# A change to a kernel

A Trainium2 kernel in Tile. Each change is traced through the code before it is run; then its result is given, and at the end why.

## The inputs

The reference program's inputs, by name, type and shape:

~~~text
L0_attn_x: float32 [16, 256, 128]
L0_attn_Wq: float32 [128, 128]
L0_attn_Wk: float32 [128, 128]
L0_attn_Wv: float32 [128, 128]
L0_attn_Wbeta: float32 [64, 128]
L0_attn_bbeta: float32 [64]
L0_attn_Wmix: float32 [64, 128]
L0_attn_bmix: float32 [64]
L0_attn_Wout: float32 [128, 128]
L0_attn_bout: float32 [128]
L0_attn_ln_g: float32 [128]
L0_attn_ln_b: float32 [128]
L0_ffn_Wr: float32 [8, 128]
L0_ffn_W1: float32 [8, 128, 512]
L0_ffn_b1: float32 [8, 512]
L0_ffn_W2: float32 [8, 512, 128]
L0_ffn_b2: float32 [8, 128]
L0_ffn_fw1: float32 [128, 512]
L0_ffn_fb1: float32 [512]
L0_ffn_fw2: float32 [512, 128]
L0_ffn_fb2: float32 [128]
L1_attn_decay: float32 [16]
L1_attn_Wq: float32 [128, 128]
L1_attn_Wv: float32 [128, 128]
L1_attn_Wg: float32 [128, 128]
L1_attn_Wo: float32 [128, 128]
L1_attn_ln_gamma: float32 [128]
L1_attn_ln_beta: float32 [128]
L1_ffn_wqkv: float32 [2, 128, 1536]
L1_ffn_q_scale: float32 [2, 64]
L1_ffn_k_scale: float32 [2, 64]
L1_ffn_wo: float32 [2, 512, 128]
L1_ffn_ln_g: float32 [2, 128]
L1_ffn_ln_b: float32 [2, 128]
L1_ffn_w1: float32 [2, 128, 682]
L1_ffn_b1: float32 [2, 682]
L1_ffn_w2: float32 [2, 341, 128]
L1_ffn_b2: float32 [2, 128]
~~~

## The kernel

This version passes the check below. Parts that the changes do not touch are left out, as marked.

~~~python
from contextlib import ExitStack
import numpy as np
import concourse.bass as bass
import concourse.tile as tile
from concourse import mybir
from concourse._compat import with_exitstack
F32 = mybir.dt.float32
BF16 = mybir.dt.bfloat16
U32 = mybir.dt.uint32
I32 = mybir.dt.int32
AF = mybir.ActivationFunctionType
ALU = mybir.AluOpType
AX = mybir.AxisListType
PSUM = bass.MemoryType.PSUM
P = 128
BATCH = 16
SEQ = 256
D = 128
TOK = BATCH * SEQ
NT = TOK // P
BW = 512
NB = TOK // BW
LN_EPS = 1e-5
NH0, HD0 = 32, 4
BMIN, BMAX = 0.85, 0.9995
DEN_EPS = 1e-6
NE = 8
INTER = 512
NIC = INTER // P
CAP = max(int(1.25 * (TOK * 2 / NE)), 4)
SLOTS = NE * CAP
NOWHERE = 2 * SLOTS
NH1, HD1 = 16, 8
DEPTH = 2
HEADS, DH = 8, 64
WIN = 64
INNER = HEADS * DH
HID = int(D * 4 * 2 / 3)
QK_SCALE = 8.0
NEG = -1e30
FCH = [(0, 128), (128, 128), (256, HID - 256)]
def _layout():
    at, n = {}, 0
    for name, width in (
        ("ident", P), ("sel", 4 * P), ("blk", NH0), ("rep4", P), ("cos", SEQ), ("sin", SEQ),
        ("behind", P), ("rep8", P), ("xpos", 4 * 2 * DH), ("desc", NE),
    ):
        at[name] = (n, width)
        n += width
    return at, n
def _tables():
    f4 = np.float32
    at, n = _layout()
    c = np.zeros((P, n), f4)
    def put(name, a):
        lo, width = at[name]
        c[: a.shape[0], lo : lo + width] = a
    put("ident", np.eye(P, dtype=f4))
    p = np.arange(P)
    own = p[:, None] % NH0 == p[None, :] // HD0
    put("sel", np.concatenate([(own & (p[:, None] // NH0 == j)) for j in range(4)], 1).astype(f4))
    put("blk", (p[:, None] // HD0 == np.arange(NH0)[None, :]).astype(f4))
    put("behind", -(p[:, None] > p[None, :]).astype(f4))
    put("rep4", (np.arange(NH0)[:, None] == p[None, :] % NH0).astype(f4))
    put("rep8", (np.arange(NH1)[:, None] == p[None, :] // HD1).astype(f4))
    half = HD0 // 2
    inv = (f4(1.0) / f4(10000.0) ** (np.arange(half, dtype=f4) / f4(half))).astype(f4)
    ang = (np.arange(SEQ, dtype=f4)[:, None] * inv[None, :]).astype(f4)
    cos, sin = np.cos(ang).astype(f4), np.sin(ang).astype(f4)
    dim = p % HD0
    put("cos", cos[:, dim % half].T)
    put("sin", (np.where(dim < half, f4(-1.0), f4(1.0))[None, :] * sin[:, dim % half]).T)
    hi = np.arange(0, DH, 2, dtype=f4)
    inv = (f4(1.0) / f4(10000.0) ** (hi / f4(DH))).astype(f4)
    t = np.arange(SEQ, dtype=f4)
    fr = (t[:, None] * inv[None, :]).astype(f4)
    fr = np.concatenate([fr, fr], 1)
    base = ((hi + f4(0.4 * DH)) / f4(1.4 * DH)).astype(f4)
    power = ((t - f4(SEQ // 2)) / f4(WIN // 2)).astype(f4)
    scale = (base[None, :] ** power[:, None]).astype(f4)
    scale = np.concatenate([scale, scale], 1)
    cos, sin = np.cos(fr).astype(f4), np.sin(fr).astype(f4)
    sin = np.concatenate([-sin[:, : DH // 2], sin[:, DH // 2 :]], 1)
    tab = np.stack([cos * scale * f4(QK_SCALE), sin * scale * f4(QK_SCALE), cos / scale, sin / scale])
    put("xpos", tab.reshape(4, 2, P, DH).transpose(2, 0, 1, 3).reshape(P, -1).astype(f4))
    put("desc", np.tile(np.arange(NE, 0, -1, dtype=f4), (P, 1)))
    return c
def _masks():
    import ml_dtypes
    p = np.arange(P)[:, None]
    j0 = np.arange(P)[None, :]
    i = p % WIN
    m1 = np.where((j0 >= i) & (j0 <= i + WIN), 0.0, NEG)
    m0 = np.where((p < WIN) & (j0 < WIN), NEG, m1)
    a = np.concatenate([np.eye(P)] + 4 * [m0] + 4 * [m1], 1)
    return a.astype(ml_dtypes.bfloat16)
@with_exitstack
def tile_kernel(ctx: ExitStack, tc: tile.TileContext, i: dict, out: bass.AP, last: int = 4):
    nc = tc.nc
    pe, dve, act, pool = nc.tensor, nc.vector, nc.scalar, nc.gpsimd
    def mm(o, lhsT, rhs, start=True, stop=True):
        pe.matmul(o, lhsT, rhs, start=start, stop=stop)
    const = ctx.enter_context(tc.tile_pool(name="const", bufs=1))
    small = ctx.enter_context(tc.tile_pool(name="small", bufs=2))
    moe = ExitStack()
    mw = moe.enter_context(tc.tile_pool(name="b_w", bufs=1, side="right"))
    first = ExitStack()
    aw = first.enter_context(tc.tile_pool(name="a_w", bufs=1))
    at, ncf = _layout()
    na, nb = at["sel"][0], at["behind"][0]
    cf = [
        (0, const.tile([P, na], F32, name="cf")),
        (na, aw.tile([P, nb - na], F32, name="cfa")),
        (nb, mw.tile([P, ncf - nb], F32, name="cfb")),
    ]
    x = const.tile([P, NT, D], F32, name="x")
    xin = i["L0_attn_x"].rearrange("b (a p) d -> p (b a) d", p=P)
    nc.sync.dma_start(out=x[:, 0:4, :], in_=xin[:, 0:4, :])
    for lo, t in cf:
        act.dma_start(out=t, in_=i["consts"][:, lo : lo + t.shape[1]])
    def con(name, rows=P):
        lo, width = at[name]
        at0, t = [g for g in cf if g[0] <= lo][-1]
        return t[:rows, lo - at0 : lo - at0 + width]
    ident = con("ident")
    def load_square(name, rows=P):
        t = (aw if name.startswith("L0_attn") else mw).tile([rows, D], F32, name="n_" + name)
        nc.sync.dma_start(out=t, in_=i[name])
        return t
    nat = {n: load_square(n) for n in ("L0_attn_Wq", "L0_attn_Wk", "L0_attn_Wv")}
    nat["L0_attn_Wbeta"] = load_square("L0_attn_Wbeta", 2 * NH0)
    nat["L0_attn_Wmix"] = load_square("L0_attn_Wmix", 2 * NH0)
    nat["L0_attn_Wout"] = load_square("L0_attn_Wout")
    for g in range(1, NB):
        nc.sync.dma_start(out=x[:, 4 * g : 4 * g + 4, :], in_=xin[:, 4 * g : 4 * g + 4, :])
    bm = aw.tile([NH0, 2, 2], F32, name="bm")
    act.dma_start(out=bm[:, 0, :], in_=i["L0_attn_bbeta"].rearrange("(h m) -> h m", m=2))
    act.dma_start(out=bm[:, 1, :], in_=i["L0_attn_bmix"].rearrange("(h m) -> h m", m=2))
    bout = aw.tile([1, D], F32, name="bout")
    act.dma_start(out=bout, in_=i["L0_attn_bout"].unsqueeze(0))
    g0 = aw.tile([P, D], F32, name="g0")
    act.dma_start(out=g0, in_=i["L0_attn_ln_g"].partition_broadcast(P))
    b0 = aw.tile([P, D], F32, name="b0")
    act.dma_start(out=b0, in_=i["L0_attn_ln_b"].partition_broadcast(P))
    nat["L0_ffn_Wr"] = load_square("L0_ffn_Wr", NE)
    fw1 = mw.tile([P, INTER], F32, name="fw1")
    nc.sync.dma_start(out=fw1, in_=i["L0_ffn_fw1"])
    fw2 = mw.tile([P, NIC, D], F32, name="fw2")
    nc.sync.dma_start(out=fw2, in_=i["L0_ffn_fw2"].rearrange("(c p) d -> p c d", p=P))
    w1 = mw.tile([P, NE, INTER], F32, name="w1")
    w2 = mw.tile([P, NE, NIC, D], F32, name="w2")
# ... lines 152 to 154 left out
    brow = mw.tile([(NE + 1) * NIC, P], F32, name="brow")
    act.dma_start(out=brow[0 : NE * NIC, :], in_=i["L0_ffn_b1"].rearrange("e (c p) -> (e c) p", p=P))
    act.dma_start(out=brow[NE * NIC :, :], in_=i["L0_ffn_fb1"].rearrange("(c p) -> c p", p=P))
    b2row = mw.tile([NE + 1, D], F32, name="b2row")
    act.dma_start(out=b2row[0:NE, :], in_=i["L0_ffn_b2"])
    act.dma_start(out=b2row[NE : NE + 1, :], in_=i["L0_ffn_fb2"].unsqueeze(0))
    for n in ("L1_attn_Wq", "L1_attn_Wv", "L1_attn_Wg", "L1_attn_Wo"):
        nat[n] = load_square(n)
    dec = mw.tile([NH1, 1], F32, name="dec")
    act.dma_start(out=dec, in_=i["L1_attn_decay"].unsqueeze(1))
    NV = 2 + 8 * DEPTH
    vrow = mw.tile([NV, P], F32, name="vrow")
    pool.memset(vrow, 0.0)
    act.dma_start(out=vrow[0:1, :], in_=i["L1_attn_ln_gamma"].unsqueeze(0))
    act.dma_start(out=vrow[1:2, :], in_=i["L1_attn_ln_beta"].unsqueeze(0))
    for l in range(DEPTH):
        r = 2 + 8 * l
# ... lines 172 to 180 left out
    eps = const.tile([P, 1], F32, name="eps")
    pool.memset(eps, LN_EPS)
    deneps = const.tile([P, 1], F32, name="deneps")
    pool.memset(deneps, DEN_EPS)
    halfc = const.tile([P, 1], F32, name="halfc")
    pool.memset(halfc, 0.5)
    ones = const.tile([P, P], F32, name="ones")
    pool.memset(ones, 1.0)
    xs = tc.dram_tile([SLOTS, D], F32, name="xs")
    ys = tc.dram_tile([SLOTS, D], F32, name="ys")
    zeros = mw.tile([P, 8 * D], F32, name="zeros")
# ... lines 192 to 196 left out
    def stats(mv, n, *parts):
        st = small.tile([P, len(parts), 6], F32, tag="bnst", name="bnst", bufs=4)
        for q, a in enumerate(parts):
            dve.bn_stats(st[:, q, :], a)
        dve.bn_aggr(mv[:, n, :], st.rearrange("p a b -> p (a b)"))
    def rstd(mv, n=NT):
        r = small.tile([P, n], F32, tag="rstd", name="rstd")
        act.activation(r, mv[:, :, 1], AF.Sqrt, bias=eps)
        dve.reciprocal(r, r)
        return r
    def normalize(eng, o, a, mv, r, n):
        eng.tensor_scalar(o, a, mv[:, n, 0:1], r[:, n : n + 1], ALU.subtract, ALU.mult)
    def transposed(ps, name, n=P):
        t = ps.tile([P, BW], F32, tag="tr", name="wtr")
        pe.transpose(t[:, :n], nat[name], ident[:n, :n])
        return t[:, :n]
    with ExitStack() as c:
        ap = c.enter_context(tc.tile_pool(name="a_big", bufs=1))
        wk = c.enter_context(tc.tile_pool(name="a_wk", bufs=2))
        pp = c.enter_context(tc.tile_pool(name="a_pp", bufs=3, space=PSUM))
        pb = c.enter_context(tc.tile_pool(name="a_pb", bufs=2, space=PSUM))
        pz = c.enter_context(tc.tile_pool(name="a_pz", bufs=1, space=PSUM))
        py = c.enter_context(tc.tile_pool(name="a_py", bufs=1, space=PSUM))
        po = c.enter_context(tc.tile_pool(name="a_po", bufs=1, space=PSUM))
        wt = {}
        def new_w(name, n=P):
            wt[name] = ap.tile([P, n], F32, name="w_" + name)
            return wt[name]
        def turned(name, n=P):
            t = pp.tile([P, BW], F32, tag="pp", name="wtr")
            pe.transpose(t[:, :n], nat[name], ident[:n, :n])
            return t[:, :n]
        for name, key in (("L0_attn_Wk", "k"), ("L0_attn_Wq", "q")):
# ... lines 230 to 235 left out
        wz = ap.tile([P, 3, NH0], F32, name="wz")
        t = turned("L0_attn_Wbeta", 2 * NH0).rearrange("p (h m) -> p m h", m=2)
        act.copy(wz[:, 0:2, :], t)
        t = turned("L0_attn_Wmix", 2 * NH0)
        mixw = ap.tile([P, NH0, 2], F32, name="mixw")
        act.copy(mixw.rearrange("p h m -> p (h m)"), t)
        dve.tensor_tensor(wz[:, 2, :], mixw[:, :, 0], mixw[:, :, 1], ALU.subtract)
        t = turned("L0_attn_Wv").rearrange("p (h c) -> p h c", c=HD0)
        for cc in range(HD0):
            dve.tensor_copy(
                new_w(f"v{cc}").rearrange("p (h d) -> p h d", d=HD0),
                t[:, :, cc : cc + 1].to_broadcast([P, NH0, HD0]),
            )
        dh = ap.tile([P, D], F32, name="dh")
        dve.tensor_copy(
            dh.rearrange("p (c h) -> p c h", c=HD0), nat["L0_attn_Wout"].rearrange("p (h c) -> p c h", c=HD0)
        )
        nat["dh"] = dh
        act.copy(new_w("o"), turned("dh"))
        bd = ap.tile([NH0, 3], F32, name="bd")
        dve.tensor_copy(bd[:, 0:2], bm[:, 0, :])
        dve.tensor_tensor(bd[:, 2:3], bm[:, 1, 0:1], bm[:, 1, 1:2], ALU.subtract)
        t = pp.tile([P, BW], F32, tag="pp", name="btr")
        mm(t[:, 0:3], con("rep4", NH0), bd)
        bcol = ap.tile([P, 3], F32, name="bcol")
        dve.tensor_scalar(bcol, t[:, 0:3], 0.5, None, ALU.mult)
        seqs = lambda a: a.rearrange("p (s t) -> p s t", t=SEQ)
        cosb = con("cos").unsqueeze(1).to_broadcast([P, 2, SEQ])
        sinb = con("sin").unsqueeze(1).to_broadcast([P, 2, SEQ])
        sel = con("sel").rearrange("p (j q) -> p j q", j=4)
        blk = con("blk")
        quarter = lambda j: slice(j * NH0, (j + 1) * NH0)
        js = lambda j: slice(j * P, (j + 1) * P)
        def wtile(tag, bufs=2):
            return wk.tile([P, BW], F32, tag=tag, name=tag, bufs=bufs)
        def bank(name):
            return pp.tile([P, BW], F32, tag="pp", name=name)
        class Spread:
            def __init__(self):
                self.mv = wk.tile([P, 8, 2], F32, tag="mv", name="mv", bufs=3)
                self.lo, self.hi = 8, 0
            def take(self, at, *parts):
                stats(self.mv, at, *parts)
                self.lo, self.hi = min(self.lo, at), max(self.hi, at + 1)
            def sqrt(self):
                self.rs = wk.tile([P, 8], F32, tag="rs", name="rs", bufs=3)
                self.nm = wk.tile([P, 8], F32, tag="nm", name="nm", bufs=3)
                self.w = slice(self.lo, self.hi)
                act.activation(self.rs[:, self.w], self.mv[:, self.w, 1], AF.Sqrt, bias=eps)
            def scales(self):
                w = self.w
                dve.reciprocal(self.rs[:, w], self.rs[:, w])
                dve.scalar_tensor_tensor(self.nm[:, w], self.mv[:, w, 0], -1.0, self.rs[:, w], ALU.mult, ALU.mult)
            def row(self, o, a, at):
                act.activation(o, a, AF.Identity, bias=self.nm[:, at : at + 1], scale=self.rs[:, at : at + 1])
        class Linear:
            def __init__(self, b):
                self.b = b
                self.f, self.rope, self.v, self.kv, self.s = {}, {}, {}, {}, {}
            def measure_x(self, sp):
                for j in range(4):
                    sp.take(4 + j, x[:, 4 * self.b + j, :])
            def rows_x(self, sp):
                self.h = wtile("h", 2)
                for j in range(4):
                    sp.row(self.h[:, js(j)], x[:, 4 * self.b + j, :], 4 + j)
            def turn(self):
                pt = bank("ht")
                for j in range(4):
                    pe.transpose(pt[:, js(j)], self.h[:, js(j)], ident)
                self.hT = wtile("hT", 4)
                act.copy(self.hT, pt)
            def proj(self, w):
                o = bank("pp")
                mm(o, wt[w], self.hT)
                return o
            def rotate(self, key):
                ps, pr = self.proj(key), self.proj(key + "r")
                t1, t2 = wtile("t1"), wtile("t2")
                dve.tensor_tensor(seqs(t1), seqs(ps), cosb, ALU.mult)
                dve.tensor_tensor(seqs(t2), seqs(pr), sinb, ALU.mult)
                pool.tensor_tensor(t1, t1, t2, ALU.add)
                self.rope[key] = t1
            def raised(self, key):
                e = self.f[key] = wtile("phi" + key, 2)
                act.activation(e, self.rope[key], AF.Relu, scale=-1.0)
                act.activation(e, e, AF.Exp, scale=-1.0)
            def feature(self, key):
                e = self.f[key]
                dve.scalar_tensor_tensor(e, self.rope[key], 0.0, e, ALU.max, ALU.add)
            def gates(self):
                z = pz.tile([P, BW], F32, tag="pz", name="z")
                for m in range(3):
                    for j in range(4):
                        mm(z[quarter(j), js(m)], wz[:, m, :], self.hT[:, js(j)])
                self.bt = wk.tile([P, 2, P], F32, tag="bt", name="bt")
                th = wk.tile([P, P], F32, tag="th", name="th")
                for m in range(3):
                    act.activation(self.bt[:, m, :] if m < 2 else th, z[:, js(m)], AF.Tanh, bias=bcol[:, m : m + 1], scale=0.5)
                act.activation(self.bt, self.bt, AF.Identity, bias=halfc, scale=0.5)
                self.mx = wk.tile([P, 2, P], F32, tag="mx", name="mx")
                for m in range(2):
                    act.activation(self.mx[:, m, :], th, AF.Identity, bias=halfc, scale=0.5 if m == 0 else -0.5)
            def clip(self):
                dve.tensor_scalar(self.bt, self.bt, BMIN, BMAX, ALU.max, ALU.min)
                for j in (0, 2):
                    pool.memset(self.bt[quarter(j), :, 0:1], 0.0)
            def spread_beta(self, m):
                if m == 0:
                    self.beta = []
                t = pb.tile([P, BW], F32, tag="pb", name="beta")
                for j in range(4):
                    mm(t[:, js(j)], sel[:, j, :], self.bt[:, m, :])
                self.beta.append(t)
            def value(self, cc):
                self.v[cc] = self.proj(f"v{cc}")
            def weigh(self, cc):
                self.kv[cc] = wtile(f"kv{cc}")
                dve.tensor_tensor(self.kv[cc], self.f["k"], self.v[cc], ALU.mult)
            def scan(self, m, cc):
                s = self.s[m, cc] = wtile("s", 8)
                a = self.f["k"] if cc == HD0 else self.kv[cc]
                dve.tensor_tensor_scan(s, self.beta[m], a, 0.0, ALU.mult, ALU.add)
            def product(self, m, cc):
                s = self.s[m, cc]
                pool.tensor_tensor(s, s, self.f["q"] if cc == HD0 else self.q[m], ALU.mult)
            def den(self):
                t = pz.tile([P, BW], F32, tag="pz", name="den")
                for m in range(2):
                    for j in range(4):
                        mm(t[quarter(j), js(m)], blk, self.s[m, HD0][:, js(j)])
                self.rd = wk.tile([P, 2, P], F32, tag="rd", name="rd")
                act.activation(self.rd.rearrange("p m t -> p (m t)"), t[:, 0 : 2 * P], AF.Identity, bias=deneps)
            def share(self):
                dve.reciprocal(self.rd, self.rd)
                pool.tensor_tensor(self.rd, self.rd, self.mx, ALU.mult)
            def query(self, m):
                if m == 0:
                    self.q = []
                t = bank("r")
                for j in range(4):
                    mm(t[:, js(j)], sel[:, j, :], self.rd[:, m, :])
                q = wtile(f"q{m}")
                dve.tensor_tensor(q, self.f["q"], t, ALU.mult)
                self.q.append(q)
            def add(self, m, cc):
                if m == 0 and cc == 0:
                    self.y = py.tile([P, BW], F32, tag="py", name="y")
                mm(self.y[quarter(cc), :], blk, self.s[m, cc], start=m == 0, stop=m == 1)
            def gather(self):
                self.ys = wtile("ys")
                act.copy(self.ys, self.y)
            def project(self):
                self.z = po.tile([P, BW], F32, tag="po", name="po")
                for j in range(4):
                    mm(self.z[:, js(j)], self.hT[:, js(j)], ident, stop=False)
                    mm(self.z[:, js(j)], ones[0:1, :], bout, start=False, stop=False)
                    mm(self.z[:, js(j)], self.ys[:, js(j)], wt["o"], start=False)
            def measure_z(self, sp):
                for j in range(4):
                    sp.take(j, self.z[:, js(j)])
            def rows_z(self, sp):
                self.o = wk.tile([P, 4, D], F32, tag="o", name="o")
                for j in range(4):
                    sp.row(self.o[:, j, :], self.z[:, js(j)], j)
            def close(self):
                xb = x[:, 4 * self.b : 4 * self.b + 4, :]
                wide = lambda a: a.unsqueeze(1).to_broadcast([P, 4, D])
                pool.tensor_tensor(self.o, self.o, wide(g0), ALU.mult)
                pool.tensor_tensor(xb, xb, wide(b0), ALU.add)
                pool.tensor_tensor(xb, xb, self.o, ALU.add)
        blocks = [Linear(b) for b in range(NB)]
        with tc.manual_schedule():
            for t in range(-2, NB + 1):
                def do(ahead, step, *a):
                    if 0 <= t + ahead < NB:
                        getattr(blocks[t + ahead], step)(*a)
                sp = Spread()
                do(-1, "gather")
                do(0, "scan", 0, HD0)
                do(0, "scan", 1, HD0)
                do(0, "product", 0, HD0)
                do(0, "product", 1, HD0)
                do(-1, "project")
                do(2, "measure_x", sp)
                do(-1, "measure_z", sp)
                sp.sqrt()
                do(1, "rotate", "k")
                do(0, "den")
                do(1, "rotate", "q")
                sp.scales()
                do(1, "gates")
                do(0, "scan", 0, 0)
                do(0, "scan", 0, 1)
                do(0, "share")
                do(-1, "rows_z", sp)
                do(1, "raised", "k")
                do(1, "raised", "q")
                do(2, "rows_x", sp)
                do(0, "scan", 0, 2)
                do(1, "clip")
                do(0, "scan", 0, 3)
                do(-1, "close")
                do(0, "query", 0)
                do(0, "query", 1)
                do(2, "turn")
                do(1, "feature", "k")
                do(1, "feature", "q")
                do(1, "spread_beta", 0)
                do(1, "value", 0)
                for cc in range(HD0):
                    do(0, "product", 0, cc)
                    do(0, "add", 0, cc)
                for cc in range(HD0):
                    do(0, "scan", 1, cc)
                    do(1, "weigh", cc)
                    do(0, "product", 1, cc)
                    do(1, "value", cc + 1) if cc + 1 < HD0 else do(1, "spread_beta", 1)
                    do(0, "add", 1, cc - 1) if cc else None
                do(0, "add", 1, HD0 - 1)
    first.close()
    dw = ctx.enter_context(tc.tile_pool(name="d_w", bufs=1))
    wqkv = dw.tile([P, DEPTH, 3 * INNER], F32, name="wqkv")
    nc.sync.dma_start(out=wqkv, in_=i["L1_ffn_wqkv"].rearrange("l p o -> p l o"))
    wo = dw.tile([P, DEPTH, INNER // P, D], F32, name="wo")
    fa = dw.tile([P, DEPTH, 2 * HID], F32, name="fa")
    nc.sync.dma_start(out=fa, in_=i["L1_ffn_w1"].rearrange("l p o -> p l o"))
    fb = dw.tile([P, DEPTH, 3, D], F32, name="fb")
# ... lines 464 to 467 left out
    fb2 = dw.tile([P, DEPTH, D], F32, name="fb2")
    for l in range(DEPTH):
        act.dma_start(out=fb2[:, l, :], in_=i["L1_ffn_b2"][l].partition_broadcast(P))
    qks = dw.tile([P, DEPTH, 2, DH], F32, name="qks")
# ... lines 472 to 474 left out
    maskb = dw.tile([P, P + 8 * P], BF16, name="maskb")
    act.dma_start(out=maskb, in_=i["masks"])
    with ExitStack() as c:
        ap = c.enter_context(tc.tile_pool(name="b_big", bufs=1))
        wk = c.enter_context(tc.tile_pool(name="b_wk", bufs=2))
        tr = c.enter_context(tc.tile_pool(name="b_tr", bufs=2, space=PSUM))
        ph = c.enter_context(tc.tile_pool(name="b_ph", bufs=4, space=PSUM))
        py = c.enter_context(tc.tile_pool(name="b_py", bufs=2, space=PSUM))
        wr = ap.tile([P, NE], F32, name="wr")
        act.copy(wr, transposed(tr, "L0_ffn_Wr", NE))
        nb1 = (NE + 1) * NIC
        t = tr.tile([P, BW], F32, tag="tr", name="b1t")
        pe.transpose(t[:, :nb1], brow, ident[:nb1, :nb1])
        b1c = ap.tile([P, nb1], F32, name="b1c")
        act.copy(b1c, t[:, :nb1])
        cols = dw.tile([P, NV], F32, name="cols")
        t = tr.tile([P, BW], F32, tag="tr", name="vt")
        pe.transpose(t[:, :NV], vrow, ident[:NV, :NV])
        act.copy(cols, t[:, :NV])
        cw = {}
        for key in ("q", "v", "g", "o"):
            cw[key] = dw.tile([P, P], F32, name="c_" + key)
# ... lines 497 to 499 left out
        t = tr.tile([P, BW], F32, tag="tr", name="dt")
        mm(t[:, 0:1], con("rep8", NH1), dec)
        lamc = dw.tile([P, 1], F32, name="lamc")
        dve.tensor_copy(lamc, t[:, 0:1])
        lam = dw.tile([P, 2, SEQ], F32, name="lam")
# ... lines 505 to 512 left out
        for l in range(DEPTH):
            tb = dw.tile([P, 4, 2, DH], F32, name=f"tabs{l}")
# ... lines 515 to 524 left out
        mv = ap.tile([P, NT, 2], F32, name="mv")
# ... lines 526 to 528 left out
        hT = ap.tile([P, NT, P], F32, name="hT")
        hn = ap.tile([P, NT, D], F32, name="hn")
        lg = ap.tile([P, NT, NE], F32, name="lg")
        for b in range(NB):
            pt = tr.tile([P, BW], F32, tag="tr", name="ht")
# ... lines 534 to 538 left out
            pl = tr.tile([P, BW], F32, tag="tr", name="pl")
# ... lines 540 to 542 left out
        def ffn(src, width, wa, bias0, wb, use):
            hid = wk.tile([P, NIC, BW], F32, tag="hid", name="hid")
            for ci in range(NIC):
                t = ph.tile([P, BW], F32, tag="ph", name="ph")
# ... lines 547 to 550 left out
            t = py.tile([P, BW], F32, tag="py", name="py")
# ... lines 552 to 556 left out
        def rt(tag, shape=S3, dtype=F32):
            return ap.tile(shape, dtype, name="r_" + tag)
        def bc(a):
            return a.unsqueeze(2).to_broadcast(S3)
# ... lines 561 to 588 left out
        for e in range(NE):
            el = wk.tile([P, NT], F32, tag="el", name="el")
            dve.tensor_tensor(el, match[:, :, e], ok, ALU.mult)
            pos = tr.tile([P, BW], F32, tag="tr", name="pos")
            mm(pos[:, 0:NT], con("behind"), el)
            mm(pos[:, NT : 2 * NT], ones, el)
            run = wk.tile([P, NT], F32, tag="run", name="run")
            dve.tensor_tensor_scan(run, ones[:, 0:NT], pos[:, NT : 2 * NT], 0.0, ALU.mult, ALU.add)
            dve.tensor_tensor(run, run, pos[:, 0:NT], ALU.add)
            over = wk.tile([P, NT], F32, tag="over", name="over")
# ... lines 599 to 605 left out
        for k in range(2):
# ... lines 607 to 612 left out
            idx = dw.tile([P, NT], U32, name=f"outof{k}")
# ... lines 614 to 627 left out
        sh = [dw.tile([P, NT], F32, name=f"share{k}") for k in range(2)]
# ... lines 629 to 637 left out
        for b in range(NB):
            tw = tr.tile([P, BW], F32, tag="tr", name="wT")
            for j in range(4):
                pe.transpose(tw[: NE + 1, j * P : (j + 1) * P], w9[:, 4 * b + j, :], ident)
            wT = wk.tile([NE + 1, BW], F32, tag="wT", name="wT")
            act.copy(wT, tw[: NE + 1, :])
            t2 = tr.tile([P, BW], F32, tag="tr", name="bw")
# ... lines 645 to 648 left out
            def add_fallback(t, b=b):
                for j in range(4):
                    n = 4 * b + j
                    dve.scalar_tensor_tensor(
                        x[:, n, :], t[:, j * P : (j + 1) * P], w9[:, n, NE : NE + 1], x[:, n, :], ALU.mult, ALU.add
                    )
            ffn(hT[:, 4 * b : 4 * b + 4, :].rearrange("p n t -> p (n t)"), BW, fw1, NE * NIC, fw2, add_fallback)
        for e in range(NE):
            for lo in range(0, CAP, BW):
                width = min(BW, CAP - lo)
                rows = slice(e * CAP + lo, e * CAP + lo + width)
                xe = wk.tile([P, 4, D], F32, tag="xe", name="xe", bufs=4)
# ... lines 661 to 663 left out
                pt = tr.tile([P, BW], F32, tag="tr", name="et")
                for j in range(width // P):
                    pe.transpose(pt[:, j * P : (j + 1) * P], xe[:, j, :], ident)
                xT = wk.tile([P, BW], F32, tag="xT", name="xT", bufs=3)
                dve.tensor_copy(xT[:, :width], pt[:, :width])
                def keep(t, rows=rows, width=width):
                    ye = wk.tile([P, BW], F32, tag="ye", name="ye", bufs=3)
                    dve.tensor_copy(ye[:, :width], t)
                    nc.sync.dma_start(
                        out=ys[rows, :].rearrange("(j p) d -> p j d", p=P),
                        in_=ye[:, :width].rearrange("p (j d) -> p j d", d=D),
                    )
                ffn(xT[:, :width], width, w1[:, e, :], e * NIC, w2[:, e, :, :], keep)
    moe.close()
    with ExitStack() as c:
        ap = c.enter_context(tc.tile_pool(name="d_big", bufs=1))
        wk = c.enter_context(tc.tile_pool(name="d_wk", bufs=2))
        pm = c.enter_context(tc.tile_pool(name="d_pm", bufs=4, space=PSUM))
        pq = c.enter_context(tc.tile_pool(name="d_pq", bufs=2, space=PSUM))
        pS = c.enter_context(tc.tile_pool(name="d_ps", bufs=2, space=PSUM))
        def bank():
            return pm.tile([P, BW], F32, tag="pm", name="pm")
        def bank2():
            return pq.tile([P, BW], F32, tag="pq", name="pq")
        def powered(o, a, lo, first):
            dve.tensor_scalar(o, a, lo, None, first)
            pool.tensor_tensor(o, o, mhalf.to_broadcast(list(o.shape)), ALU.pow)
        mhalf = ap.tile([P, 1], F32, name="mhalf")
        pool.memset(mhalf, -0.5)
        u = ap.tile([P, NT, D], F32, name="u")
        mv = ap.tile([P, NT, 2], F32, name="mv")
        rs = ap.tile([P, NT], F32, name="rs")
        up = ap.tile([P, NT, DH], F32, name="up")
# ... lines 697 to 701 left out
        hTs, kTs, vs_, sums, norms = {}, {}, {}, {}, {}
        magic = ap.tile([P, 1], F32, name="magic")
        pool.memset(magic, float(0x5F3759DF))
        class Tile:
            def __init__(self, l, n):
                self.l, self.n, self.a = l, n, n % 2
            def project(self):
                l, n, a = self.l, self.n, self.a
                b, j = n // 4, n % 4
                if j == 0:
                    sums[l, b] = wk.tile([P, 4 * 2 * HEADS], F32, tag="ss", name="ss")
                self.rot = rot = wk.tile([P, 2, INNER], F32, tag="rot", name="rot", bufs=6)
                ss = sums[l, b].rearrange("p (j k h) -> p j k h", j=4, k=2)
                for k in (1, 0):
                    ps = bank2()
                    mm(ps, hTs[l, b][:, j * P : (j + 1) * P], wqkv[:, l, k * INNER : (k + 1) * INNER])
                    sq = wk.tile([P, INNER], F32, tag="sq", name="sq")
                    act.activation(sq, ps, AF.Square)
                    t2 = wk.tile([P, INNER], F32, tag="t2", name="t2", bufs=3)
                    act.copy(t2, ps)
                    wide = lambda a: a.unsqueeze(1).to_broadcast([P, HEADS, DH])
                    dve.tensor_tensor(heads(rot[:, k, :]), heads(ps), wide(tabs[l][:, 2 * k, a, :]), ALU.mult)
                    dve.tensor_reduce(ss[:, j, k, :], heads(sq), AX.X, ALU.add)
                    pool.tensor_tensor(heads(t2), heads(t2), wide(tabs[l][:, 2 * k + 1, a, :]), ALU.mult)
                    halves = lambda a: a.rearrange("p (h z d) -> p h z d", z=2, d=H2)
                    pool.tensor_tensor(halves(rot[:, k, :]), halves(rot[:, k, :]), halves(t2)[:, :, ::-1, :], ALU.add)
            def root(self):
# ... lines 729 to 732 left out
                y = wk.tile([P, n], F32, tag="rn", name="rn")
                t = wk.tile([P, n], F32, tag="nt", name="nt", bufs=1)
# ... lines 735 to 743 left out
            def values(self):
                l, n, a = self.l, self.n, self.a
                ps = bank()
                mm(ps, hTs[l, n // 4][:, n % 4 * P : (n % 4 + 1) * P], wqkv[:, l, 2 * INNER : 3 * INNER])
                v = wk.tile([P, HEADS, DH + 1], F32, tag="v", name="v", bufs=5)
                pool.memset(v[:, :, DH : DH + 1], 1.0)
                act.copy(v[:, :, 0:DH], heads(ps))
                vs = wk.tile([P, HEADS, DH + 1], F32, tag="vs", name="vs", bufs=4)
                before = vs_[l, n - 1][1] if a else v
                nc.sync.dma_start(out=vs[DH:P], in_=v[0:DH])
                nc.sync.dma_start(out=vs[0:DH], in_=before[DH:P])
                vs_[l, n] = (vs, v)
            def unit(self):
                for k in (1, 0):
                    ro = heads(self.rot[:, k, :])
                    rn = norms[self.l, self.n // 4][:, self.n % 4, k, :].unsqueeze(2).to_broadcast([P, HEADS, DH])
                    pool.tensor_tensor(ro, ro, rn, ALU.mult)
            def turn(self):
                l, n, a = self.l, self.n, self.a
                if a == 0:
                    kTs[l, n] = wk.tile([P, HEADS // 2, SEQ], F32, tag="kT", name="kT")
                self.kT = kTs[l, n - a]
                self.qT = wk.tile([P, HEADS // 2, P], F32, tag="qT", name="qT")
                for k in (1, 0):
                    ps = bank()
                    for hp in range(HEADS // 2):
                        pe.transpose(ps[:, hp * P : (hp + 1) * P], self.rot[:, k, hp * P : (hp + 1) * P], ident)
                    o = self.kT[:, :, a * P : (a + 1) * P] if k else self.qT
                    (dve.tensor_copy if k == 0 and n % 4 in (2, 3) else act.copy)(o, ps.rearrange("p (h t) -> p h t", t=P))
            def scores(self):
# ... lines 774 to 776 left out
                for q in range(2):
                    S.append(pS.tile([P, 4, P], F32, tag="S", name="S"))
# ... lines 779 to 791 left out
            def lower(self):
                ng = wk.tile([P, 2, 4], F32, tag="ng", name="ng", bufs=3)
                self.ex = ex = wk.tile([P, 2, 4, P], F32, tag="ex", name="ex")
                for q in range(2):
                    dve.tensor_reduce(ng[:, q, :], self.S[q], AX.X, ALU.max, negate=True)
                    dve.tensor_tensor(ex[:, q], self.S[q], ng[:, q, :].unsqueeze(2).to_broadcast([P, 4, P]), ALU.add)
            def raised(self):
                for q in range(2):
                    act.activation(self.ex[:, q], self.ex[:, q], AF.Exp)
            def flip(self):
                self.pT = []
                for q in range(2):
                    ps = bank()
                    for hp in range(4):
                        pe.transpose(ps[:, hp * P : (hp + 1) * P], self.ex[:, q, hp, :], ident)
                    t = wk.tile([P, 4, P], F32, tag=f"pT{q}", name="pT")
                    act.copy(t.rearrange("p h t -> p (h t)"), ps)
                    self.pT.append(t)
            def finish(self):
                l, n = self.l, self.n
                self.o = o = wk.tile([P, 4, 2, DH], F32, tag="o", name="o")
# ... lines 813 to 818 left out
                rc = wk.tile([P, 2, 4, 1], F32, tag="rc", name="rc", bufs=3)
# ... lines 820 to 822 left out
            def back(self):
                ps = bank()
                for ci in range(INNER // P):
                    pe.transpose(ps[:, ci * P : (ci + 1) * P], self.o[:, ci].rearrange("p q d -> p (q d)"), ident)
                self.oT = wk.tile([P, INNER], F32, tag="oT", name="oT")
                act.copy(self.oT, ps)
            def outward(self):
                l, n = self.l, self.n
                ps = bank()
                for ci in range(INNER // P):
                    mm(ps[:, :D], self.oT[:, ci * P : (ci + 1) * P], wo[:, l, ci, :], start=ci == 0, stop=ci == INNER // P - 1)
                dve.tensor_tensor(u[:, n, :], u[:, n, :], ps[:, :D], ALU.add)
                if n % 2:
                    q = n // 2
                    nc.sync.dma_start(out=upv[1:113, q], in_=uv[0:112, q, :, DH:D])
                    nc.sync.dma_start(out=upv[113:128, q], in_=uv[112:127, q, :, DH:D])
                    nc.sync.dma_start(out=upv[0:1, q, 1, :], in_=uv[127:128, q, 0, DH:D])
        def columns(l, b):
            pt = bank()
            for j in range(4):
                pe.transpose(pt[:, j * P : (j + 1) * P], u[:, 4 * b + j, :], ident)
            hTs[l, b] = hT = wk.tile([P, BW], F32, tag="hT", name="hT")
            act.copy(hT[0:DH, :], pt[0:DH, :])
            hs = hT[DH:P, :].rearrange("p (s t) -> p s t", t=SEQ)
            ps = pt[DH:P, :].rearrange("p (s t) -> p s t", t=SEQ)
            pool.memset(hs[:, :, 0:1], 0.0)
            act.copy(hs[:, :, 1:SEQ], ps[:, :, 0 : SEQ - 1])
        class Row:
            def __init__(self, n):
                self.n = n
            def fetch(self):
                self.g = []
                for k in range(2):
                    g = wk.tile([P, D], F32, tag="g", name="g", bufs=4)
                    pool.indirect_dma_start(
                        out=g, out_offset=None,
                        in_=ys, in_offset=bass.IndirectOffsetOnAxis(ap=outof[k][:, self.n : self.n + 1], axis=0),
                        bounds_check=SLOTS - 1, oob_is_err=False,
                    )
                    self.g.append(g)
            def add(self):
                for k in range(2):
                    dve.scalar_tensor_tensor(
                        x[:, self.n, :], self.g[k], sh[k][:, self.n : self.n + 1], x[:, self.n, :], ALU.mult, ALU.add
                    )
        class Decay:
            def __init__(self, b):
                self.b, self.ns = b, range(4 * b, 4 * b + 4)
                self.bs = slice(4 * b, 4 * b + 4)
            def spread(self, src):
                self.mv = wk.tile([P, 4, 2], F32, tag="cmv", name="cmv", bufs=4)
                self.rs = wk.tile([P, 4], F32, tag="crs", name="crs", bufs=4)
                for j in range(4):
                    stats(self.mv, j, src(j))
                powered(self.rs, self.mv[:, :, 1], LN_EPS, ALU.add)
            def rows(self, src, dst):
                nm = wk.tile([P, 4], F32, tag="cnm", name="cnm", bufs=4)
                dve.scalar_tensor_tensor(nm, self.mv[:, :, 0], -1.0, self.rs, ALU.mult, ALU.mult)
                for j in range(4):
                    act.activation(dst(j), src(j), AF.Identity, bias=nm[:, j : j + 1], scale=self.rs[:, j : j + 1])
            def x_row(self, j):
                return x[:, self.ns[j], :]
            def y_row(self, j):
                return self.y[:, j * P : (j + 1) * P]
            def u_row(self, j):
                return u[:, self.ns[j], :]
            def measure_x(self):
                self.spread(self.x_row)
            def rows_x(self):
                self.y = wk.tile([P, BW], F32, tag="cy", name="cy")
                self.rows(self.x_row, self.y_row)
            def turn_x(self):
                pt = bank()
                for j in range(4):
                    pe.transpose(pt[:, j * P : (j + 1) * P], self.y_row(j), ident)
                self.cT = wk.tile([P, BW], F32, tag="cT", name="cT", bufs=1)
                act.copy(self.cT, pt)
            def decay(self):
                ps = {}
                for key in ("v", "g", "q"):
                    ps[key] = bank()
                    mm(ps[key], cw[key], self.cT)
                st = self.st = wk.tile([P, BW], F32, tag="st", name="st")
                dve.tensor_tensor_scan(st, lamf, ps["v"], 0.0, ALU.mult, ALU.add)
                self.gate = wk.tile([P, BW], F32, tag="gate", name="gate", bufs=1)
                act.activation(self.gate, ps["g"], AF.Tanh, scale=0.5)
                dve.scalar_tensor_tensor(self.gate, self.gate, 1.0, ps["g"], ALU.add, ALU.mult)
                dve.tensor_tensor(st, st, ps["q"], ALU.mult)
            def turn_y(self):
                pt = bank()
                for j in range(4):
                    pe.transpose(pt[:, j * P : (j + 1) * P], self.st[:, j * P : (j + 1) * P], ident)
                self.y = wk.tile([P, BW], F32, tag="cy", name="cy")
                act.copy(self.y, pt)
            def measure_y(self):
                self.spread(self.y_row)
            def rows_y(self):
                self.rows(self.y_row, self.y_row)
            def gated(self):
                pt = bank()
                for j in range(4):
                    pe.transpose(pt[:, j * P : (j + 1) * P], self.y_row(j), ident)
                self.st = wk.tile([P, BW], F32, tag="st", name="st")
                act.activation(self.st, pt, AF.Identity, bias=cols[:, 1:2], scale=cols[:, 0:1])
                pool.tensor_tensor(self.st, self.st, self.gate, ALU.mult)
            def project(self):
                po = bank()
                for j in range(4):
                    js = slice(j * P, (j + 1) * P)
                    mm(po[:, js], self.st[:, js], cw["o"])
                xb = x[:, self.bs, :].rearrange("p n d -> p (n d)")
                dve.tensor_tensor(xb, xb, po, ALU.add)
            def rows_u(self):
                self.rows(self.x_row, self.u_row)
        class Feed:
            def __init__(self, l, b):
                self.l, self.b, self.vc = l, b, 2 + 8 * l
                self.ns = range(4 * b, 4 * b + 4)
            def measure(self, part):
                for n in self.ns[2 * part : 2 * part + 2]:
                    stats(mv, n, u[:, n, 0:DH], up[:, n, :])
                if part:
                    powered(rs[:, 4 * self.b : 4 * self.b + 4], mv[:, 4 * self.b : 4 * self.b + 4, 1], LN_EPS, ALU.add)
            def rows(self):
                bs = slice(self.ns[0], self.ns[0] + 4)
                dve.scalar_tensor_tensor(nm[:, bs], mv[:, bs, 0], -1.0, rs[:, bs], ALU.mult, ALU.mult)
                self.hn = []
                for n in self.ns:
                    hn = wk.tile([P, D], F32, tag="hn", name="hn", bufs=4)
                    for o, a in ((hn[:, 0:DH], u[:, n, 0:DH]), (hn[:, DH:D], up[:, n, :])):
                        act.activation(o, a, AF.Identity, bias=nm[:, n : n + 1], scale=rs[:, n : n + 1])
                    self.hn.append(hn)
            def columns(self):
                vc = self.vc
                pt = bank()
                for j in range(4):
                    pe.transpose(pt[:, j * P : (j + 1) * P], self.hn[j], ident)
                self.hT = wk.tile([P, BW], F32, tag="hT2", name="hT2", bufs=1)
                act.activation(self.hT, pt, AF.Identity, bias=cols[:, vc + 1 : vc + 2], scale=cols[:, vc : vc + 1])
                ub = u[:, self.ns[0] : self.ns[0] + 4, :]
                pool.tensor_tensor(ub, ub, fb2[:, self.l, :].unsqueeze(1).to_broadcast([P, 4, D]), ALU.add)
            def gates(self):
                self.ge = []
                for ci, (lo, w) in enumerate(FCH):
                    pg = bank2() if ci < 2 else bank()
                    mm(pg[:w], fa[:, self.l, HID + lo : HID + lo + w], self.hT)
                    ge = wk.tile([P, BW], F32, tag="ge", name="ge", bufs=3)
                    act.activation(ge[:w], pg[:w], AF.Gelu, bias=cols[:w, self.vc + 5 + ci : self.vc + 6 + ci])
                    self.ge.append(ge)
            def hidden(self):
                self.hid = wk.tile([P, 3, BW], F32, tag="hid", name="hid", bufs=1)
                for ci, (lo, w) in enumerate(FCH):
                    pa = bank2() if ci < 2 else bank()
                    mm(pa[:w], fa[:, self.l, lo : lo + w], self.hT)
                    dve.scalar_tensor_tensor(
                        self.hid[:w, ci, :], pa[:w], cols[:w, self.vc + 2 + ci : self.vc + 3 + ci], self.ge[ci][:w],
                        ALU.add, ALU.mult,
                    )
            def close(self):
                l, b = self.l, self.b
                po = bank()
                for j in range(4):
                    js = slice(j * P, (j + 1) * P)
                    for ci, (lo, w) in enumerate(FCH):
                        mm(po[:, js], self.hid[:w, ci, js], fb[:w, l, ci, :], start=ci == 0, stop=ci == 2)
                ub = u[:, 4 * b : 4 * b + 4, :].rearrange("p n d -> p (n d)")
                dve.tensor_tensor(ub, ub, po, ALU.add)
                if l == DEPTH - 1:
                    xb = x[:, 4 * b : 4 * b + 4, :].rearrange("p n d -> p (n d)")
                    pool.tensor_tensor(xb, xb, ub, ALU.add)
                    nc.sync.dma_start(
                        out=out.rearrange("b (a p) d -> p (b a) d", p=P)[:, 4 * b : 4 * b + 4, :],
                        in_=x[:, 4 * b : 4 * b + 4, :],
                    )
        nm = ap.tile([P, NT], F32, name="nm")
        tiles = [Tile(l, n) for l in range(DEPTH) for n in range(NT)]
# ... lines 999 to 1001 left out
        N = len(tiles)
        with tc.manual_schedule():
            for t in range(-22, N + 9):
                def do(step, lag, of=tiles):
                    if 0 <= t + lag < len(of):
                        getattr(of[t + lag], step)()
                def by_block(of, step, lag, *part):
                    q, r = divmod(t - lag, 4)
                    if r == 0 and 0 <= q < len(of):
                        getattr(of[q], step)(*part)
                def feed(*a):
                    by_block(feeds, *a)
                def dec(*a):
                    by_block(decays, *a)
# ... lines 1016 to 1050 left out
_INS = [
# ... lines 1052 to 1058 left out
def _build(inputs, last=4):
    import concourse.bacc as bacc
    nc = bacc.Bacc("TRN2", target_bir_lowering=False, num_devices=1)
    arrays, args = {}, {}
    given = {n: np.ascontiguousarray(inputs[n]) for n in _INS} | {"consts": _tables(), "masks": _masks()}
    for name, a in given.items():
        arrays[f"in_{name}_dram"] = a
        args[name] = nc.dram_tensor(f"in_{name}_dram", a.shape, mybir.dt.from_np(a.dtype), kind="ExternalInput").ap()
    out = nc.dram_tensor("out_0_dram", (BATCH, SEQ, D), F32, kind="ExternalOutput").ap()
    with tile.TileContext(nc) as tc:
        tile_kernel(tc, args, out, last)
    return nc, arrays
def kernel(**inputs):
    from concourse.bass_utils import run_bass_kernel_spmd
    nc, arrays = _build(inputs)
    r = run_bass_kernel_spmd(nc, [arrays], core_ids=[0])
    return r.results[0]["out_0_dram"]
~~~

## The check

Each version is built for the chip and then run in the instruction-level simulator with its race detector on. The run must end, and the outputs must be finite and agree with the reference within bounds. A version can fail by a data race, a semaphore race, a deadlock, NaN or inf, wrong values, a read of memory that it has not written, or a refusal by the build. The simulator fills memory that was never written with NaN and refuses most reads of bytes that still belong to an earlier tile. Tile gives a tile its slot at its first write; tiles of one tag take their slots in the order in which the code first writes them, while other ready work may be reordered; a deadlock over slots is found when the kernel is built.

## Change 1, to the kernel above

~~~diff
--- before.py
+++ after.py
@@ -42,7 +42,7 @@
 def _layout():
     at, n = {}, 0
     for name, width in (
-        ("ident", P), ("sel", 4 * P), ("blk", NH0), ("rep4", P), ("cos", SEQ), ("sin", SEQ),
+        ("ident", P), ("sel", P), ("blk", NH0), ("rep4", P), ("cos", SEQ), ("sin", SEQ),
         ("behind", P), ("rep8", P), ("xpos", 4 * 2 * DH), ("desc", NE),
     ):
         at[name] = (n, width)
@@ -57,8 +57,7 @@
         c[: a.shape[0], lo : lo + width] = a
     put("ident", np.eye(P, dtype=f4))
     p = np.arange(P)
-    own = p[:, None] % NH0 == p[None, :] // HD0
-    put("sel", np.concatenate([(own & (p[:, None] // NH0 == j)) for j in range(4)], 1).astype(f4))
+    put("sel", (p[:, None] % NH0 == p[None, :] // HD0).astype(f4))
     put("blk", (p[:, None] // HD0 == np.arange(NH0)[None, :]).astype(f4))
     put("behind", -(p[:, None] > p[None, :]).astype(f4))
     put("rep4", (np.arange(NH0)[:, None] == p[None, :] % NH0).astype(f4))
@@ -136,8 +135,9 @@
     bm = aw.tile([NH0, 2, 2], F32, name="bm")
     act.dma_start(out=bm[:, 0, :], in_=i["L0_attn_bbeta"].rearrange("(h m) -> h m", m=2))
     act.dma_start(out=bm[:, 1, :], in_=i["L0_attn_bmix"].rearrange("(h m) -> h m", m=2))
-    bout = aw.tile([1, D], F32, name="bout")
-    act.dma_start(out=bout, in_=i["L0_attn_bout"].unsqueeze(0))
+    bout = aw.tile([1, 4, D], F32, name="bout")
+    for j in range(4):
+        act.dma_start(out=bout[:, j, :], in_=i["L0_attn_bout"].unsqueeze(0))
     g0 = aw.tile([P, D], F32, name="g0")
     act.dma_start(out=g0, in_=i["L0_attn_ln_g"].partition_broadcast(P))
     b0 = aw.tile([P, D], F32, name="b0")
@@ -262,7 +262,7 @@
         seqs = lambda a: a.rearrange("p (s t) -> p s t", t=SEQ)
         cosb = con("cos").unsqueeze(1).to_broadcast([P, 2, SEQ])
         sinb = con("sin").unsqueeze(1).to_broadcast([P, 2, SEQ])
-        sel = con("sel").rearrange("p (j q) -> p j q", j=4)
+        sel = con("sel")
         blk = con("blk")
         quarter = lambda j: slice(j * NH0, (j + 1) * NH0)
         js = lambda j: slice(j * P, (j + 1) * P)
@@ -345,7 +345,7 @@
                     self.beta = []
                 t = pb.tile([P, BW], F32, tag="pb", name="beta")
                 for j in range(4):
-                    mm(t[:, js(j)], sel[:, j, :], self.bt[:, m, :])
+                    mm(t[:, js(j)], sel[quarter(j)], self.bt[quarter(j), m, :])
                 self.beta.append(t)
             def value(self, cc):
                 self.v[cc] = self.proj(f"v{cc}")
@@ -374,7 +374,7 @@
                     self.q = []
                 t = bank("r")
                 for j in range(4):
-                    mm(t[:, js(j)], sel[:, j, :], self.rd[:, m, :])
+                    mm(t[:, js(j)], sel[quarter(j)], self.rd[quarter(j), m, :])
                 q = wtile(f"q{m}")
                 dve.tensor_tensor(q, self.f["q"], t, ALU.mult)
                 self.q.append(q)
@@ -387,10 +387,10 @@
                 act.copy(self.ys, self.y)
             def project(self):
                 self.z = po.tile([P, BW], F32, tag="po", name="po")
-                for j in range(4):
-                    mm(self.z[:, js(j)], self.hT[:, js(j)], ident, stop=False)
-                    mm(self.z[:, js(j)], ones[0:1, :], bout, start=False, stop=False)
-                    mm(self.z[:, js(j)], self.ys[:, js(j)], wt["o"], start=False)
+                mm(self.z, ones[0:1, :], bout.rearrange("p j d -> p (j d)"), stop=False)
+                for j in range(4):
+                    mm(self.z[:, js(j)], self.hT[:, js(j)], ident, start=False, stop=False)
+                    mm(self.z[:, js(j)], self.ys[:, js(j)], wt["o"], start=False, stop=j == 3)
             def measure_z(self, sp):
                 for j in range(4):
                     sp.take(j, self.z[:, js(j)])
@@ -411,47 +411,52 @@
                     if 0 <= t + ahead < NB:
                         getattr(blocks[t + ahead], step)(*a)
                 sp = Spread()
-                do(-1, "gather")
                 do(0, "scan", 0, HD0)
                 do(0, "scan", 1, HD0)
                 do(0, "product", 0, HD0)
                 do(0, "product", 1, HD0)
+                do(-1, "gather")
+                do(2, "measure_x", sp)
+                do(1, "rotate", "k")
+                do(0, "den")
                 do(-1, "project")
-                do(2, "measure_x", sp)
+                do(1, "rotate", "q")
+                do(0, "share")
+                do(1, "gates")
                 do(-1, "measure_z", sp)
                 sp.sqrt()
-                do(1, "rotate", "k")
-                do(0, "den")
-                do(1, "rotate", "q")
+                do(0, "scan", 0, 0)
+                do(0, "query", 0)
+                do(0, "query", 1)
                 sp.scales()
-                do(1, "gates")
-                do(0, "scan", 0, 0)
-                do(0, "scan", 0, 1)
-                do(0, "share")
-                do(-1, "rows_z", sp)
                 do(1, "raised", "k")
                 do(1, "raised", "q")
+                do(-1, "rows_z", sp)
                 do(2, "rows_x", sp)
-                do(0, "scan", 0, 2)
-                do(1, "clip")
-                do(0, "scan", 0, 3)
-                do(-1, "close")
-                do(0, "query", 0)
-                do(0, "query", 1)
+                for cc in range(HD0):
+                    do(0, "product", 0, cc)
+                    if cc + 1 < HD0:
+                        do(0, "scan", 0, cc + 1)
+                    if cc == 1:
+                        do(1, "clip")
                 do(2, "turn")
                 do(1, "feature", "k")
-                do(1, "feature", "q")
+                do(1, "value", 0)
+                do(1, "value", 1)
                 do(1, "spread_beta", 0)
-                do(1, "value", 0)
-                for cc in range(HD0):
-                    do(0, "product", 0, cc)
-                    do(0, "add", 0, cc)
                 for cc in range(HD0):
                     do(0, "scan", 1, cc)
                     do(1, "weigh", cc)
+                    do(0, "add", 0, cc)
+                    if cc + 2 < HD0:
+                        do(1, "value", cc + 2)
+                    if cc == 1:
+                        do(1, "feature", "q")
+                        do(-1, "close")
                     do(0, "product", 1, cc)
-                    do(1, "value", cc + 1) if cc + 1 < HD0 else do(1, "spread_beta", 1)
-                    do(0, "add", 1, cc - 1) if cc else None
+                    if cc:
+                        do(0, "add", 1, cc - 1)
+                do(1, "spread_beta", 1)
                 do(0, "add", 1, HD0 - 1)
     first.close()
     dw = ctx.enter_context(tc.tile_pool(name="d_w", bufs=1))
~~~

### Trace

1. Hunks in order.
- `_layout`: "sel" narrows from 512 to 128 columns; `cfa` shrinks, and later offsets move through `at`.
- `_tables`: `sel[p,q] = (p%32 == q//4)`, without the `p//32 == j` mask.
- `bout` becomes [1,4,128], filled by four ACT-queue DMAs.
- `sel` becomes a plain [128,128] view.
- `spread_beta`: K=32 matmuls on `sel[quarter(j)]` and `bt[quarter(j), m, :]` into a "pb" tile.
- `query`: the same with `rd`, into a "pp" tile.
- `project`: one 512-wide bias matmul first, then eight accumulating ones, in "po".
- Schedule: steps reordered; tags "pp" (3), "pb" (2), "pz", "py", "po" (1 each), "s" (8), "kv*", "phi*", "t1".

2. Values of `sel`. The old sum over 128 rows was masked to p//32 == j. The new one sums over rows 32j..32j+31 with the same `p%32 == q//4`. For j=1, q=5, both pick p=33. lhsT and rhs are each [32,128] and start at the same partition 32j, so the arithmetic is unchanged.

3. `bout`. Four DMAs write columns 0:128 to 384:512 of partition 0, so the "p (j d)" view is fully written before `project` reads it. N=512 fp32 fills exactly one bank.

4. Flags in `project`. The bias matmul has lhsT `ones[0:1, :]` (M=128) and start=True. It clears the bank's bits on all four quadrants, then writes and sets all 512 columns. The eight later matmuls have start=False and add. Each column block receives bias + hT·ident + ys·Wo, as before.

The bias matmul has K=1 at row 0 and the others have K=128. All cover rows from partition 0, so none sits on a disjoint row strip.

5. Do the new K=32 matmuls collide in PSUM? `t = pb.tile([P, BW], F32, ...)` is 512 × 4 B = 2048 B per partition, one bank. The loop `mm(t[:, js(j)], sel[quarter(j)], self.bt[quarter(j), m, :])` gives:
- j=0: operands on partitions 0–31, output partitions 0–127, columns 0–127.
- j=1: operands on 32–63, columns 128–255.
- j=2: operands on 64–95, columns 256–383.
- j=3: operands on 96–127, columns 384–511.

The Trainium skill, "TensorE: Matmul & The Clock Gate", states that the row of the tile position follows the operands' start partition, that 0/32/64/96 are the legal positions, and that K=32 matmuls in distinct row groups run concurrently, starting about 4 ns apart. The operands are therefore legal, and these are four different row tiles.

The Trainium skill, "PSUM — Partial Sum Buffer", states that different row tiles may not access one bank at the same time and that software must synchronise them. It reports a collision error for two such writes into one bank × quadrant at four or more fp32 columns. Here each write has 128 columns and covers all four quadrants of the same bank.

Does anything order them? The column ranges are disjoint, so no data dependency links them. Tile gives two TensorE instructions queue order only, which does not separate row tiles. The loop has no wait between them. The old form used K=128 for every j, a single full-row tile. This is an unordered bank conflict. `query` repeats it with `t = bank("r")`.

`gates`, `den` and `add` write `quarter(j)` of the output with K=128. Those are column tiles on disjoint quadrants, which the same page allows.

6. Names before use. For block b:
- `measure_x`, `rows_x` and `turn` run at t=b−2.
- At t=b−1 the order is rotate k, rotate q, gates, raised, clip (cc==1 of the first loop), feature k, value 0 and 1, spread_beta 0, weigh, feature q, spread_beta 1. `clip` precedes `spread_beta`, `feature k` precedes `weigh 0`, and value cc+2 is made two trips before its `weigh`.
- At t=b: den, share, query, then products. `mx` comes from t−1, and `q` exists before `product(0,0)`.
- `Spread`: both measures precede `sqrt`, and `scales` precedes both `rows`. At t=−2 the range is 4:8, at t=8 it is 0:4, and in the middle trips 0:8, all written.
- `close` follows `rows_z`.

Every read has its writer earlier in program order.

7. Slots of "pp" (3), middle trip. Tiles in order: k, kr, q, qr, r0, r1, ht, v0, v1, v2, v3.
- qr waits on k's reader, the first DVE multiply, which is already issued.
- r0 waits on kr, r1 on q and ht on qr; all those readers are earlier.
- v0 takes r0's slot, v1 takes r1's, and v2 takes ht's, freed by `act.copy(self.hT, pt)`.
- v3 (made at cc=1) takes v0's slot, freed by `weigh 0` at cc=0.
- Next trip: k needs v1 (`weigh 1`), kr needs v2 and q needs v3; all were issued in the previous trip.

No tile waits on a later reader.

8. Slots of "pb" (2). `spread_beta 0` of b+1 needs beta0(b), whose last reader is `scan(0,3)` in the first cc loop, earlier. `spread_beta 1` needs beta1(b), whose last reader is `scan(1,3)`, just before it. Both are free in time.

9. "pz", "py" and "po" (1 each).
- den(b) follows the Tanh reads of z(b) from t−1. z(b+1) follows the activation that reads den(b).
- y(b) at `add(0,0)` follows `gather` of b−1 at the head of the trip.
- z in "po" is last read by `rows_z` one trip before the next `project`.
- In y, `add(0,cc)` starts quadrant cc, and `add(1,cc)` comes at cc+1 or at the end. Trip cc=1 issues add(0,1) on quadrant 1 and add(1,0) on quadrant 0, so no group clears another's bits.

10. "s" (8) holds ten tiles per block. Tiles 9 and 10, scan(1,2) and scan(1,3), take the slots of the two HD0 scans, freed by `den`. The next block's first two take those of s(0,0) and s(0,1), freed by `add`. Its scan(0,0) to scan(0,3) take slots freed by the previous trip's adds. The ring turns.

11. SBUF tags with 2 slots.
- "t1": k(b+1) and q(b+1) wait on `feature k` and `feature q` of b, both at t−1.
- "t2": freed by the Pool add in `rotate`.
- "phik", "phiq", "kv", "q0/q1": the new tile replaces that of b−1, which is finished.
- "hT" (4): blocks b−1 to b+2 are live, exactly four.

Space: `cfa` loses 1536 B per partition and `bout` gains 1536 B. PSUM stays at 3+2+1+1+1 = 8 banks. The left-out lines (ffn, finish, root, scores) are not touched by the diff.

12. Weighing. Values, names, flags and slot rings all close, so wrong values, unwritten reads and deadlock are not expected. The open fault is step 5: four row-tile matmuls into one bank with queue order only. It is present on every schedule, first at t=−1 in `spread_beta 0` of block 0, and again in every `query`. The uncertainty is whether the race detector models row tiles, or whether the build refuses the pattern first. The forecast is a PSUM bank conflict, reported as a data race.

Verdict before the run: it fails with a data race (chance of passing: 27 in 100).

### Result

The version failed with a data race.

~~~text
PsumBankConflict: PSUM bank conflict (core 0): PE WRITE(beta_373) and the earlier PE WRITE(beta_373) both use PSUM bank 3, partitions 0-31, and nothing orders them: the earlier instruction is PE instruction #34 and engine PE is only synchronized with PE instructions through #27. PSUM collision: two Tensor Engine matmuls from different row tiles (stationary operands at SBUF partitions 0 and 32, tiling mode 32x128) write the same PSUM bank quadrant (partitions 0-127 and 0-127) without ordering. The PE array runs different row tiles of one tiling mode concurrently; on trn2 this is NRT error 1004 (PSUM_COLLISION) at 4 or more fp32 columns per matmul and silently wrong sums at 1-2 columns.
Prior Instruction I-374 :  PE Matmult wait:S[Pool_49]>=9 out=[dt.float32@beta_373_set:[[512, 128], [1, 128]]] in=[dt.float32@bt_333_set:[[256, 32], [1, 128]], dt.float32@cfa_68_set:[[800, 32], [1, 128]]] start_tensor_calc=True stop_tensor_calc=True tile_size=(32, 128) tile_position=(0, 0) 
Current Instruction I-375 :  PE Matmult out=[dt.float32@beta_373_set+128:[[512, 128], [1, 128]]] in=[dt.float32@bt_333_set+8192:[[256, 32], [1, 128]], dt.float32@cfa_68_set+25600:[[800, 32], [1, 128]]] start_tensor_calc=True stop_tensor_calc=True tile_size=(32, 128) tile_position=(32, 0) 
~~~

## Trying a fix

Step 5 found this: beta_373 is the tile of `spread_beta`, I-374 is j=0 at tile_position (0, 0), and I-375 is j=1 at (32, 0), in bank 3. `query` repeats it. Eight full PSUM banks leave no bank per row tile, so K=128 with the masked `sel` returns.

~~~diff
--- before.py
+++ after.py
@@ -43,5 +43,5 @@
     at, n = {}, 0
     for name, width in (
-        ("ident", P), ("sel", P), ("blk", NH0), ("rep4", P), ("cos", SEQ), ("sin", SEQ),
+        ("ident", P), ("sel", 4 * P), ("blk", NH0), ("rep4", P), ("cos", SEQ), ("sin", SEQ),
         ("behind", P), ("rep8", P), ("xpos", 4 * 2 * DH), ("desc", NE),
     ):
@@ -58,5 +58,6 @@
     put("ident", np.eye(P, dtype=f4))
     p = np.arange(P)
-    put("sel", (p[:, None] % NH0 == p[None, :] // HD0).astype(f4))
+    own = p[:, None] % NH0 == p[None, :] // HD0
+    put("sel", np.concatenate([(own & (p[:, None] // NH0 == j)) for j in range(4)], 1).astype(f4))
     put("blk", (p[:, None] // HD0 == np.arange(NH0)[None, :]).astype(f4))
     put("behind", -(p[:, None] > p[None, :]).astype(f4))
@@ -263,5 +264,5 @@
         cosb = con("cos").unsqueeze(1).to_broadcast([P, 2, SEQ])
         sinb = con("sin").unsqueeze(1).to_broadcast([P, 2, SEQ])
-        sel = con("sel")
+        sel = con("sel").rearrange("p (j q) -> p j q", j=4)
         blk = con("blk")
         quarter = lambda j: slice(j * NH0, (j + 1) * NH0)
@@ -346,5 +347,5 @@
                 t = pb.tile([P, BW], F32, tag="pb", name="beta")
                 for j in range(4):
-                    mm(t[:, js(j)], sel[quarter(j)], self.bt[quarter(j), m, :])
+                    mm(t[:, js(j)], sel[:, j, :], self.bt[:, m, :])
                 self.beta.append(t)
             def value(self, cc):
@@ -375,5 +376,5 @@
                 t = bank("r")
                 for j in range(4):
-                    mm(t[:, js(j)], sel[quarter(j)], self.rd[quarter(j), m, :])
+                    mm(t[:, js(j)], sel[:, j, :], self.rd[:, m, :])
                 q = wtile(f"q{m}")
                 dve.tensor_tensor(q, self.f["q"], t, ALU.mult)
~~~

With K=128 every matmul in `spread_beta` and `query` uses the full rows, so queue order suffices. The bias group in `project` and the new schedule stay. `cfa` regains 1536 B per partition, which with the wider `bout` puts that phase 1536 B above the passing kernel; the printed tiles suggest room. The remaining risk is a second fault in the shared accumulation group or the reordered steps, which the first message stopped short of. Chance of passing: 85 in 100.

The patched version passed the check.

The pass confirms that full-row matmuls in `spread_beta` and `query` remove the conflict, and that the bias group, the reordered steps and the wider `bout` work beside the restored `sel`; the patched version was not run on a chip. This is a cure. It gives up the 128-column `sel` and the K=32 row tiles. Keeping those would need a bank for each row tile, or a completion wait or an explicit drain between the matmuls inside the two loops.

## Why change 1 failed

The rule is in the Trainium skill, "PSUM — Partial Sum Buffer": different row tiles may not write one bank at the same time, disjoint columns do not help, and software must order them. Before the change, K=128 made every one of these matmuls a full-row tile, for which queue order is enough.

A chip would be harmed: that page reports error 1004 at four or more fp32 columns, and these matmuls write 128.

The trace in hindsight. Step 5 decided it; step 12 placed it correctly, in `spread_beta` ahead of any `query`. Step 11 has two false details, neither affecting the outcome. "exactly four": `project` of b−1 precedes `turn` of b+2, so at most three "hT" tiles are live in program order. "replaces that of b−1" for "q0/q1": `query` runs for block b with two slots, so it replaces b−2.

Two other details are loose, again without effect. Step 6's "den, share, query, then products" leaves out the two HD0 products, which come before `den`. Step 9's `gather` is the fifth call of the trip, after the HD0 scans and products, not at its head.

The runs settle step 12's doubts: the build accepts the K=32 form and the detector models row tiles. The patched version keeps the new `project`, `bout` and schedule and passes, which agrees with the conclusions of steps 3, 4 and 6–11, though no run tested those parts singly. The restored `sel` gives `cfa` back its 1536 B, and the version still fits. No step rested on left-out lines.

To carry over. When a change slices matmul operands so that they fall in different row tiles, check whether any two such matmuls with no completion wait between them write the same PSUM bank and quadrant. Disjoint columns and queue order do not separate row tiles.
